# A change to a kernel

A Trainium2 kernel in raw Bass. Each change is traced through the code before it is run; then its result is given, and at the end why.

## The inputs

From the reference program:

~~~python
kernel_name = 'mk_decoder_preln_d2_seqx_r4_46f1f1'
~~~

The reference program's inputs, by name, type and shape:

~~~text
x: float32 [4, 512, 256]
ctx_1024: float32 [4, 1601, 256]
mask_BxSxS2_bk1: bool [4, 512, 1601]
L0_attn_W_qkv: float32 [256, 2048]
L0_attn_W_z: float32 [256, 1024]
L0_attn_W_b: float32 [256, 16]
L0_attn_W_a: float32 [256, 16]
L0_attn_dt_bias: float32 [16]
L0_attn_A_log: float32 [16]
L0_attn_conv_w: float32 [2048, 4]
L0_attn_norm_w: float32 [64]
L0_attn_W_out: float32 [1024, 256]
L0_xattn_Wq: float32 [256, 1024]
L0_xattn_bq: float32 [1024]
L0_xattn_Wk: float32 [256, 1024]
L0_xattn_bk: float32 [1024]
L0_xattn_Wv: float32 [256, 1024]
L0_xattn_bv: float32 [1024]
L0_xattn_Wo: float32 [1024, 256]
L0_xattn_bo: float32 [256]
L0_ffn_w1_w: float32 [1024, 256]
L0_ffn_w1_s: float32 [1024]
L0_ffn_w2_w: float32 [1024, 256]
L0_ffn_w2_s: float32 [1024]
L0_ffn_h1_w: float32 [1024, 1024]
L0_ffn_h1_s: float32 [1024]
L0_ffn_h2_w: float32 [1024, 1024]
L0_ffn_h2_s: float32 [1024]
L0_ffn_w3_w: float32 [256, 1024]
L0_ffn_w3_s: float32 [256]
L1_attn_ln1_g: float32 [256]
L1_attn_ln1_b: float32 [256]
L1_attn_W_in: float32 [256, 1024]
L1_attn_b_in: float32 [1024]
L1_attn_conv_w: float32 [512, 4]
L1_attn_conv_b: float32 [512]
L1_attn_W_xp: float32 [512, 48]
L1_attn_W_dt: float32 [16, 512]
L1_attn_b_dt: float32 [512]
L1_attn_A_log: float32 [512, 16]
L1_attn_D_skip: float32 [512]
L1_attn_W_out: float32 [512, 256]
L1_attn_b_out: float32 [256]
L1_attn_ln2_g: float32 [256]
L1_attn_ln2_b: float32 [256]
L1_attn_W_si: float32 [256, 256]
L1_attn_b_si: float32 [256]
L1_attn_gates: float32 [16, 3]
L1_attn_alpha: float32 [16]
L1_attn_W_so: float32 [256, 256]
L1_attn_b_so: float32 [256]
L1_xattn_W_q: float32 [256, 256]
L1_xattn_b_q: float32 [256]
L1_xattn_W_k: float32 [256, 256]
L1_xattn_b_k: float32 [256]
L1_xattn_W_v: float32 [256, 256]
L1_xattn_b_v: float32 [256]
L1_xattn_W_o: float32 [256, 256]
L1_xattn_b_o: float32 [256]
L1_ffn_router_w: float32 [8, 256]
L1_ffn_W1: float32 [8, 256, 1024]
L1_ffn_b1: float32 [8, 1024]
L1_ffn_W2: float32 [8, 1024, 256]
L1_ffn_b2: float32 [8, 256]
~~~

## The kernel

This version passes the check below. Parts that the changes do not touch are left out, as marked.

~~~python
from contextlib import ExitStack
import numpy as np
import concourse.bass as bass
from concourse import mybir
ALU = mybir.AluOpType
ACT = mybir.ActivationFunctionType
AX = mybir.AxisListType.X
F32 = mybir.dt.float32
F32R = mybir.dt.float32r
BF16 = mybir.dt.bfloat16
U8 = mybir.dt.uint8
I32 = mybir.dt.int32
P = 128
B, T, D = 4, 512, 256
DC = D // P
NT = B * T // P
TB = T // P
S2 = 1601
KT = -(-S2 // P)
SW = -(-S2 // 4)
LAST = S2 - (KT - 1) * P
NEG = -1.0e30
ds = bass.ds
class Scope:
    def __init__(self, nc, name):
        self.nc, self.name, self.stack, self.sems = nc, name, ExitStack(), []
    def __enter__(self):
        return self
    def __exit__(self, *failure):
        self.stack.close()
        if self.sems:
            self.nc.clear_and_free_semaphores(self.sems)
            self.nc.all_engine_barrier()
    def sb(self, name, shape, dt=F32):
        return self.stack.enter_context(self.nc.sbuf_tensor(f"{self.name}_{name}", shape, dt))
    def ps(self, name, shape, dt=F32):
        return self.stack.enter_context(self.nc.psum_tensor(f"{self.name}_{name}", shape, dt))
    def sem(self, name):
        self.sems.append(self.nc.alloc_semaphore(f"{self.name}_{name}"))
        return self.sems[-1]
    def block(self):
        return self.stack.enter_context(self.nc.Block())
class Chain:
    def __init__(self, eng, sem, per=0, base=0):
        self.eng, self.sem, self.per, self.n, self.turn, self.base = eng, sem, per, 0, 0, base
    def start(self, turn):
        assert self.n in (0, self.per), (self.n, self.per)
        self.turn, self.n = turn, 0
# ... lines 49 to 56 left out
        made = s.sem("made")
        loaded = s.sem("loaded")
        block = s.block()
        @block.gpsimd
        def _(pool):
            nc.gpsimd.memset(c.ident[:], 0.0).then_inc(made, 1)
            nc.gpsimd.memset(c.ones[:], 1.0).then_inc(made, 1)
            nc.gpsimd.memset(c.eps[:], 1e-5).then_inc(made, 1)
            pool.wait_ge(made, 1)
            nc.gpsimd.affine_select(out=c.ident[:], in_=c.ident[:], compare_op=ALU.not_equal, fill=1.0,
                                    base=0, pattern=[[-1, P]], channel_multiplier=1).then_inc(made, 1)
        @block.sync
        def _(sp):
            sp.dma_start(c.x[:], c.dram["x"]).then_inc(loaded, 16)
            sp.wait_ge(loaded, 16)
def layernorm(nc, c, name, src, dst, gain=None, shift=None, keep=None):
# ... lines 73 to 86 left out
        block = s.block()
        def rows(t):
            return keep[:, t, :] if keep is not None else xn[:, t // 4 % 2, t % 4, :]
# ... lines 90 to 108 left out
        def _(act):
            act.wait_ge(stats_ready, 1)
            nc.scalar.activation(std[:], mv[:, :, 1], ACT.Sqrt, bias=c.eps[:]).then_inc(std_ready, 1)
            for g in range(GROUPS):
                act.wait_ge(turned, g + 1)
                for d in range(DC):
                    last = nc.scalar.activation(dst[:, d, g * 512:(g + 1) * 512], turned_ps[g % 2][:, d, :], ACT.Identity,
                                                bias=shift[:, d:d + 1] if shift is not None else 0.0,
                                                scale=gain[:, d:d + 1] if gain is not None else 1.0)
                last.then_inc(copied, 1)
        @block.tensor
        def _(pe):
            for g in range(GROUPS):
                pe.wait_ge(xn_ready, g + 1)
                if g >= 2:
                    pe.wait_ge(copied, g - 1)
                for d in range(DC):
                    for t in range(4):
                        last = nc.tensor.transpose(turned_ps[g % 2][:, d, t * P:(t + 1) * P],
                                                   rows(4 * g + t)[:, d * P:(d + 1) * P], c.ident[:])
                last.then_inc(turned, 1)
HV, HK, DK = 16, 8, 64
# ... lines 131 to 149 left out
def gated_delta_net(nc, c):
    layernorm(nc, c, "gdn_ln", c.x, c.xnT)
    NM = 2 * HK * DK // P + HV * DK // P
    HG = HV // 4
    NZ = HV * DK // 512
    with Scope(nc, "gdn") as s:
# ... lines 156 to 194 left out
        S = s.sb("S", [P, 2, P])
# ... lines 196 to 210 left out
        loaded = s.sem("loaded")
# ... lines 212 to 261 left out
        s_ready = s.sem("s_ready")
# ... lines 263 to 271 left out
        block = s.block()
        LOADS = 10 * 16
# ... lines 274 to 276 left out
        PREP, TURN, DECAY, GRAM, FIRST = 1, 2, 3, 3, 5
# ... lines 278 to 290 left out
        def _(sp):
            for dst, src in ((wqkv, "wqkv"), (convw, "conv"), (wz, "wz"), (wba, "wba"), (levels, "levels"),
                             (upto, "upto"), (wout, "wout")):
                sp.dma_start(dst[:], c.dram[f"gdn_{src}"]).then_inc(loaded, 16)
            for dst, src in ((dt_bias, "dt_bias"), (neg_a, "A_log"), (norm_w, "norm")):
                sp.dma_start(dst[:], c.dram[f"gdn_{src}"].partition_broadcast(P)).then_inc(loaded, 16)
        @block.gpsimd
        def _(pool):
            nc.gpsimd.memset(eps[:], 1e-6).then_inc(ready0, 1)
            pool.wait_ge(loaded, LOADS)
            with pool.Fori(0, B) as b:
# ... lines 302 to 310 left out
                def gated(hg, ch):
                    at = (b * HG + hg) * TB + ch
# ... lines 313 to 339 left out
        def _(act):
# ... lines 341 to 343 left out
            with act.Fori(0, B) as b:
# ... lines 345 to 388 left out
                def decays(hg, ch):
                    at = (b * HG + hg) * TB + (ch + 1)
# ... lines 391 to 421 left out
        def _(dve):
# ... lines 423 to 427 left out
            with dve.Fori(0, B) as b:
# ... lines 429 to 440 left out
                heads = lambda v: v.unsqueeze(1).broadcast_to([P, TB, HV])
# ... lines 442 to 513 left out
                def group(hg, last_heads):
                    turn = b * HG + hg
                    for ch in range(TB):
                        at = turn * TB + (ch + 1)
                        X = XX[:, ch % 2]
                        for lv in range(1, LEVELS):
                            nxt = following(hg, ch, last_heads)
# ... lines 521 to 579 left out
        def _(pe):
            pe.wait_ge(loaded, LOADS)
            pe.sem_inc(o_copied, 1)
            with pe.Fori(0, B) as b:
# ... lines 584 to 620 left out
                def turn_keys(hg, ch, first=False):
                    at = (b * HG + hg) * TB + (ch + 1)
                    k = ch % 2
                    pe.wait_ge(prep_ready, at)
                    if not first:
                        pe.wait_ge(X0_ready, at - 1)
# ... lines 627 to 630 left out
                    pe.wait_ge(S_ready, at if first else at - 1)
                    nc.tensor.matmul(gps[:], c.ones[:], Ug[:], start=True, stop=True).then_inc(grow_ready, 1)
                def gram(hg, ch, first=False):
                    at = (b * HG + hg) * TB + (ch + 1)
                    T_ = kqT[:, ch % 2]
                    pe.wait_ge(kqT_ready, at)
                    pe.wait_ge(o_copied, at if first else at - 1)
                    low, high = slice(0, DK), slice(DK, 2 * DK)
                    nc.tensor.matmul(kps[:, 0], T_[low, 0, :], T_[low, 0:2, :], start=True, stop=True).then_inc(kk_low, 1)
                    pe.wait_ge(kk_low, at)
# ... lines 641 to 647 left out
                def group(hg, last_heads):
                    turn = b * HG + hg
                    for ch in range(TB):
                        k = ch % 2
                        at = turn * TB + (ch + 1)
                        M, X = Ms[k], XX[:, k]
                        pe.wait_ge(X0_ready, at)
                        for lv in range(1, LEVELS):
# ... lines 656 to 664 left out
                            nxt = following(hg, ch, last_heads)
# ... lines 666 to 682 left out
                        if nxt:
                            pe.wait_ge(dd_ready, at + 1)
                            pe.wait_ge(PT_ready, at + 1)
# ... lines 686 to 688 left out
                        pe.wait_ge(Tm_ready, at)
                        pe.wait_ge(B_ready, at)
# ... lines 691 to 694 left out
                        pe.wait_ge(U_ready, at)
                        pe.wait_ge(PT_ready, at)
# ... lines 697 to 703 left out
                        if ch < TB - 1:
# ... lines 705 to 707 left out
                            last.then_inc(s_ready, 1)
# ... lines 709 to 713 left out
                for half in range(2):
                    pe.wait_ge(on_ready, b * 2 + (half + 1))
                    for n in range(half * (OG // 2), (half + 1) * (OG // 2)):
                        if n >= 2:
                            pe.wait_ge(oT_copied, b * OG + (n - 1))
                        for k in range(4):
                            m, t = n % (OG // 2) * 2 + k // 2, half * (TB // 2) + k % 2
                            last = nc.tensor.transpose(proj[n % 2][:, k * P:(k + 1) * P], o[:, t, m * P:(m + 1) * P], c.ident[:])
# ... lines 722 to 730 left out
                stage_end(pe, b, 2)
HPG = 4
SP = 4 * SW
KW = 64
def lay_attention(name, a, rows, wq, bq, wk, bk, wv, bv, wo, bo, heads):
    d = wv.shape[1] // heads
    def twice(w):
        w = w.reshape(*w.shape[:-1], -1, KW)
        return np.concatenate([w, w], -1)
    n = wq.shape[1] // KW
    stacks = lambda w: rows(twice(w).reshape(D, n * P)).reshape(P, DC, n, P).transpose(2, 0, 1, 3)
    p = np.arange(P)[:, None]
    return {
        f"{name}_wqk": np.stack([stacks(wq), stacks(wk)], 2),
        f"{name}_bqk": np.stack([twice(bq).T, twice(bk).T], 1),
        f"{name}_member": (p % KW // d == np.arange(HPG)).astype(np.float32),
        f"{name}_wv": rows(wv),
        f"{name}_bv": bv,
        f"{name}_wo": np.concatenate([wo.reshape(heads, d, D).transpose(1, 0, 2)] * 2, 0),
        f"{name}_bo": bo,
    }
def lay_masked_attention(a, rows, cols):
    g = lambda n: a["L0_xattn_" + n]
    o = lay_attention("xa0", a, rows, g("Wq"), g("bq"), g("Wk"), g("bk"), g("Wv"), g("bv"), g("Wo"), g("bo"), 16)
    bytes_ = np.pad(a["mask_BxSxS2_bk1"].view(np.uint8).reshape(B, TB, P, S2), [(0, 0)] * 3 + [(0, SP - S2)],
# ... lines 756 to 769 stand in the diff
    NG = heads // HPG
    VW = 256
    MV = 2 * dk
    UN = HPG * TB
    PAIRS = UN // 2
    SCALE = float(dk) ** -0.5
    KC = [(n * 512, min(512, S2 - n * 512)) for n in range(-(-S2 // 512))]
    SWW = SW + SW % 2
    if wide_heads:
        KC = KC[:2] + KC[:1:-1]
    WIDE = 3 * SW + SWW
    G4 = [(g, min(g + 4, KT)) for g in range(0, KT, 4)]
    GN = len(G4)
    NPT = 1 if wide_heads else 2
    WB = 1
    NP = 1 + len(KC)
    with Scope(nc, name) as s:
        wv = s.sb("wv", [P, DC, heads * dk])
        wo = s.sb("wo", [MV, heads, D])
        bqk = s.sb("bqk", [P, 2, heads * dk // KW])
        bv = s.sb("bv", [P, heads * dk])
        bo = s.sb("bo", [P, D])
        ctxT = s.sb("ctxT", [P, DC, S2])
        wqk = s.sb("wqk", [P, WB, 2, DC, P])
        Vf = s.sb("Vf", [P, KT, VW])
        V = s.sb("V", [P, KT, HPG, 2, dk], F32R)
        Q = s.sb("Q", [P, 2, 2, T], F32R)
        K = s.sb("K", [P, 2 if wide_heads else NG, WIDE], F32R)
        prob = s.sb("prob", [P, 2, SP])
        PT = s.sb("PT", [P, NPT, 2, KT, 2, P], F32R)
# ... lines 800 to 804 left out
        share = s.sb("share", [MV, 2 * P])
        attT = s.sb("attT", [MV, HPG, T])
        if masked:
            mask8 = s.sb("mask8", [P, TB, SW], I32)
        mask = s.sb("mask", [P, TB if masked else 1, SP], BF16)
# ... lines 810 to 812 left out
        sps = s.ps("sps", [P, 4, 512])
        tps = [s.ps(f"tps{k}", [P, 4, P]) for k in range(2)]
        pv = s.ps("pv", [P, 512])
        proj = s.ps("proj", [P, 512])
        flat = [t[:].rearrange("p a b -> p (a b)") for t in tps]
        banks = [proj[:], *flat]
        loaded = s.sem("loaded")
        pad_ready = s.sem("pad_ready")
        ctx_loaded = s.sem("ctx_loaded")
# ... lines 822 to 833 left out
        s_ready = s.sem("s_ready")
        max_ready = s.sem("max_ready")
        neg_ready = s.sem("neg_ready")
        p_ready = s.sem("p_ready")
# ... lines 838 to 842 left out
        pv_ready = s.sem("pv_ready")
        share_ready = s.sem("share_ready")
        att_ready = s.sem("att_ready")
        out_ready = s.sem("out_ready")
        added = s.sem("added")
        based = s.sem("based")
        passed = s.sem("passed")
        block = s.block()
        LOADS = (5 if wide_heads else 6) * 16
# ... lines 852 to 859 left out
        def keys(kt):
            return P if kt < KT - 1 else LAST
        def chunk(n):
            return (0, T) if n == 0 else KC[n - 1]
# ... lines 864 to 883 left out
        VALUES = {place: kt for kt, place in enumerate(places)} if wide_heads else {}
# ... lines 885 to 891 left out
        def _(sp):
            for dst, src in ((bqk, "bqk"), (wv, "wv"), (wo, "wo")) + (() if wide_heads else ((member, "member"),)):
                sp.dma_start(dst[:], c.dram[f"{name}_{src}"]).then_inc(loaded, 16)
            for dst, src in ((bv, "bv"), (bo, "bo")):
                sp.dma_start(dst[:], c.dram[f"{name}_{src}"].partition_broadcast(P)).then_inc(loaded, 16)
            with sp.Fori(0, B) as b:
                sp.wait_ge(proj_ready, b * (SN * NP) + WAHEAD)
                sp.dma_start(ctxT[:], c.dram["ctxT"][ds(b, 1)].rearrange("a p c s -> (a p) c s")).then_inc(ctx_loaded, 16)
# ... lines 900 to 908 left out
        def _(act):
            act.wait_ge(loaded, LOADS)
            with act.Fori(0, B) as b:
                def high(gr, hh, n, bank):
                    stack, col = ((b * NG + gr) * HPG + hh, gr * HPG + hh) if wide_heads else (b * NG + gr, gr)
                    act.wait_ge(proj_ready, stack * NP + (n + 1 + WAHEAD))
                    seen(act)
                    k0, w = chunk(n)
                    dst = (K[:, hh % 2 if wide_heads else gr, k0:k0 + w] if n else
                           Q[:, hh % 2, 0, :] if wide_heads else qf[:, gr, :])
                    nc.scalar.activation(dst, bank[:, 0:w], ACT.Identity, bias=bqk[:, min(n, 1), ds(col, 1)]).then_inc(proj_hi, 1)
                def head_rows(gr, hh):
                    nc.scalar.activation(Q[:, hh % 2, 0, :], qf[:, ds(gr, 1), :].rearrange("p a t -> p (a t)"), ACT.Copy,
                                         scale=member[:, hh:hh + 1]).then_inc(q_hi, 1)
                def exps(gr, u):
                    e = u % 2
                    act.wait_ge(neg_ready, (b * NG + gr) * UN + (u + 1))
                    nc.scalar.activation(prob[:, e, :], prob[:, e, :], ACT.Exp, bias=neg[:, e:e + 1], scale=SCALE,
                                         accum_out=total[:, e:e + 1]).then_inc(p_ready, 1)
                def group(gr, last):
                    turn = b * NG + gr
                    def turned_high(u, g):
                        k0, k1 = G4[g]
# ... lines 932 to 945 left out
                    for u in range(UN):
                        hh, q = divmod(u, TB)
                        nxt = following(gr, u, last)
# ... lines 949 to 983 left out
        def _(dve):
# ... lines 985 to 992 left out
            with dve.Fori(0, B) as b:
# ... lines 994 to 1007 left out
                def low(gr, hh, n, bank):
                    stack, col = ((b * NG + gr) * HPG + hh, gr * HPG + hh) if wide_heads else (b * NG + gr, gr)
                    k0, w = chunk(n)
# ... lines 1011 to 1029 left out
                def row_max(gr, u):
                    e = u % 2
                    at = (b * NG + gr) * UN + (u + 1)
                    dve.wait_ge(s_ready, at)
                    seen(dve)
                    parts = lambda v: v.rearrange("p (n k) -> p n k", k=SW)
                    nc.vector.tensor_tensor_reduce(parts(prob[:, e, :]), sps[:, :, 0:SW], parts(mask[:, u % TB if masked else 0, :]),
                                                   1.0, -3.0e38, ALU.add, ALU.max, mx[:, e:e + 1]).then_inc(max_ready, 1)
                    dve.wait_ge(max_ready, at)
                    nc.vector.tensor_scalar(neg[:, e:e + 1], mx[:, e:e + 1], -SCALE, None, ALU.mult).then_inc(neg_ready, 1)
                def group(gr, last):
                    turn = b * NG + gr
                    def turned_low(u, g):
                        k0, k1 = G4[g]
# ... lines 1044 to 1060 left out
                    def add_output(number, half):
                        rows = c.x[:, ds(b * TB + half * (TB // 2), TB // 2), :]
                        dve.wait_ge(out_ready, turn * OUTS + (number + 1))
                        nc.vector.tensor_tensor(rows, rows, half_bank(half)[:].rearrange("p (t d) -> p t d", d=D), ALU.add
                                                ).then_inc(added, 1)
# ... lines 1066 to 1076 left out
                    for u in range(UN):
                        hh, q = divmod(u, TB)
                        nxt = following(gr, u, last)
# ... lines 1080 to 1125 left out
        def _(pe):
# ... lines 1127 to 1130 left out
            with pe.Fori(0, B) as b:
# ... lines 1132 to 1140 left out
                def project(gr, hh, n, bank):
                    stack = (b * NG + gr) * HPG + hh if wide_heads else b * NG + gr
# ... lines 1143 to 1147 left out
                    k0, w = chunk(n)
# ... lines 1149 to 1153 left out
                def scores(gr, u):
# ... lines 1155 to 1170 left out
                def group(gr, last_group):
                    turn = b * NG + gr
                    def turned(u, g):
                        k0, k1 = G4[g]
                        if g == 0:
                            pe.wait_ge(p_ready, turn * UN + (u + 1))
# ... lines 1177 to 1184 left out
                    def output(pair, kts, halves=0):
                        hh = pair // 2
                        if kts[0] == 0:
# ... lines 1188 to 1192 left out
                            else:
                                pe.wait_ge(att_ready, turn * PAIRS + pair)
# ... lines 1195 to 1200 left out
                        if kts[-1] == KT - 1:
                            nc.tensor.matmul(pv[0:MV, 2 * P:4 * P], c.ones[:, 0:MV],
                                             diag[:, pair % 2].rearrange("p a q -> p (a q)"),
                                             start=True, stop=True).then_inc(pv_ready, 1)
                    def out_product(number, half, members, tiles, pairs):
                        pe.wait_ge(added, turn * OUTS + (number - half + START))
                        if tiles and not half and not last_group:
                            pe.wait_ge(v_copied, (turn + 1) * KT + tiles)
                        pe.wait_ge(att_ready, turn * PAIRS + pairs)
                        seen(pe)
                        for t in range(TB // 2):
                            at = half * (TB // 2) + t
                            for hh in members:
                                last = nc.tensor.matmul(half_bank(half)[:, t * D:(t + 1) * D], attT[:, hh, at * P:(at + 1) * P],
                                                        wo[:, ds(gr * HPG + hh, 1), :].rearrange("p a d -> p (a d)"),
                                                        start=(hh == members[0]), stop=(hh == members[-1]))
                        last.then_inc(out_ready, 1)
                    for u in range(UN):
                        hh, q = divmod(u, TB)
                        nxt = following(gr, u, last_group)
                        def beside(place):
                            stack = (turn * HPG + hh + 1) * NP
                            if (hh, q, place) in VALUES and not last_group:
                                kt = VALUES[hh, q, place]
                                if kt:
                                    pe.wait_ge(v_copied, (turn + 1) * KT + kt)
                                if (q, place) == (3, "C") and hh:
                                    pe.wait_ge(added, turn * OUTS + (2 * hh - 1 + START))
                                if (q, place) == (0, "C"):
                                    pe.wait_ge(proj_lo, stack + 1)
                                if (q, place) == (2, "B"):
                                    pe.wait_ge(proj_lo, stack + 5)
                                seen(pe)
                                values(gr + 1, kt, proj)
                            if (q, place) in NEXT and next_head(gr, hh, last_group):
                                n = NEXT[q, place]
                                if n == 0:
                                    if not last_group and hh:
                                        pe.wait_ge(v_copied, (turn + 1) * KT + (VALUES[hh, 0, "A"] + 1))
                                    pe.wait_ge(added, turn * OUTS + (2 * max(hh - 1, 0) + START))
                                elif n == 2:
                                    pe.wait_ge(att_ready, turn * PAIRS + 2 * hh)
                                else:
                                    pe.wait_ge(proj_lo, stack + (n if n != 3 else 2))
                                    if n == 1 and not hh and not last_group:
                                        pe.wait_ge(v_copied, (turn + 1) * KT + 1)
                                seen(pe)
                                project(*next_head(gr, hh, last_group), n, bank_of(n))
                            if wide_heads and place == "A" and q % 2 == 0 and u >= 2:
                                if q == 2 and next_head(gr, hh, last_group):
                                    pe.wait_ge(proj_lo, stack + 3)
                                output(u // 2 - 1, range(KT), 2 * max(hh - 1, 0))
                            if not wide_heads and place != "C" and u >= 2:
                                n = u % 2 * 2 + (place == "B")
                                output(u // 2 - 1, range(KT * n // 4, KT * (n + 1) // 4))
                            if hh >= 1 and (q, place) in OUT:
                                half = OUT[q, place]
                                out_product((hh - 1) * 2 + half, half, [hh - 1], VALUES.get((hh, 2, "B"), -1) + 1, 2 * hh + half)
                        if nxt:
                            scores(*nxt)
# ... lines 1261 to 1267 left out
                    output(PAIRS - 1, range(KT), OUTS - 2)
                    for half in range(2):
                        out_product(OUTS - 2 + half, half, [HPG - 1] if wide_heads else list(range(HPG)), KT if wide_heads else 0,
# ... lines 1271 to 1273 left out
                if wide_heads:
                    done = 0
                    for n in range(NP):
                        if n >= 1:
                            pe.wait_ge(proj_lo, b * (SN * NP) + n)
                            seen(pe)
                        project(0, 0, n, proj)
                        upto = KT * (n + 1) // NP
                        for kt in range(done, upto):
                            if kt >= 2:
                                pe.wait_ge(v_copied, b * (NG * KT) + (kt - 1))
                                seen(pe)
                            values(0, kt, flat[kt % 2])
                        done = upto
                    pe.wait_ge(v_copied, b * (NG * KT) + KT)
                    pe.wait_ge(proj_lo, b * (SN * NP) + NP)
                else:
                    for kt in range(KT):
                        if kt >= 2:
                            pe.wait_ge(v_copied, b * KT + (kt - 1))
                            seen(pe)
                        values(0, kt, flat[kt % 2])
                    pe.wait_ge(v_copied, b * KT + KT)
                    seen(pe)
                    for m in range(NG * NP):
                        if m >= 3:
                            pe.wait_ge(proj_lo, b * (NG * NP) + (m - 2))
                            seen(pe)
                        project(m // NP, 0, m % NP, banks[m % 3])
                    pe.wait_ge(proj_lo, b * (NG * NP) + NG * NP)
# ... lines 1304 to 1309 stand in the diff
    g = lambda n: a["L0_ffn_" + n]
    o = {f"ffn_{n}": rows(g(n + "_w").T) for n in ("w1", "w2", "h1", "h2", "w3")}
    o.update({f"ffn_{n}_s": cols(g(n + "_s")) for n in ("w1", "w2", "h1", "h2")})
    o["ffn_w3_s"] = g("w3_s")
    return o
def ternary_mlp(nc, c):
    layernorm(nc, c, "ffn_ln", c.x, c.xnT)
    NB = B * T // 512
    NT4 = 512 // P
    with Scope(nc, "ffn") as s:
        names = ("w1", "w2", "h1", "h2", "w3")
        w = {n: s.sb(n, list(c.dram[f"ffn_{n}"].shape)) for n in names}
        sc = {n: s.sb(n + "_s", [P, MH]) for n in names[:4]}
        w3_s = s.sb("w3_s", [P, D])
        gate = s.sb("gate", [P, 2, 512])
        hid = [s.sb(f"hid{k}", [P, MH, 512]) for k in range(3)]
        scaled = s.sb("scaled", [P, 2, D])
        up = [s.ps(f"up{k}", [P, 512]) for k in range(2)]
        lin = [s.ps(f"lin{k}", [P, 512]) for k in range(2)]
        mid = [s.ps(f"mid{k}", [P, 512]) for k in range(2)]
        low = [s.ps(f"low{k}", [P, 512]) for k in range(2)]
        loaded = {n: s.sem(n + "_loaded") for n in names}
        scales = s.sem("scales")
        up_ready = s.sem("up_ready")
        gate_ready = s.sem("gate_ready")
# ... lines 1335 to 1340 left out
        block = s.block()
        SCALES = 5 * 16
        @block.sync
        def _(sp):
            for n in ("w1", "w2", "h1", "h2"):
                sp.dma_start(sc[n][:], c.dram[f"ffn_{n}_s"]).then_inc(scales, 16)
            sp.dma_start(w3_s[:], c.dram["ffn_w3_s"].partition_broadcast(P)).then_inc(scales, 16)
            for n in names:
                sp.dma_start(w[n][:], c.dram[f"ffn_{n}"]).then_inc(loaded[n], 16)
# ... lines 1350 to 1460 left out
        loaded = s.sem("loaded")
        block = s.block()
        @block.sync
        def _(sp):
            sp.dma_start(ln[:], c.dram["scan_ln"]).then_inc(loaded, 16)
            sp.wait_ge(loaded, 16)
def scan_channels(nc, c, xa):
    with Scope(nc, "scan") as s:
# ... lines 1469 to 1501 left out
        loaded = s.sem("loaded")
# ... lines 1503 to 1537 left out
        block = s.block()
        LOADS = 12 * 16
# ... lines 1540 to 1547 left out
        def _(sp):
            for dst, src in ((win, "win"), (b_in, "bin"), (convw, "conv"), (conv_b, "conv_b"), (wxp, "wxp"), (wdt, "wdt"),
                             (b_dt, "bdt"), (neg_a, "A_log"), (skip, "skip"), (wout, "wout"), (pick, "pick")):
                sp.dma_start(dst[:], c.dram[f"scan_{src}"]).then_inc(loaded, 16)
            sp.dma_start(b_out[:], c.dram["scan_bout"].partition_broadcast(P)).then_inc(loaded, 16)
# ... lines 1553 to 1704 left out
        def _(pe):
# ... lines 1706 to 1709 left out
            with pe.Fori(0, B) as b:
# ... lines 1711 to 1727 left out
                def spread(e, k, turn):
                    dst, sem = ((B_ps, B_spread), (C_ps, C_spread))[e]
                    pe.wait_ge(pick_ready, turn + 1)
                    pe.sem_inc(passed, 1)
                    nc.tensor.matmul(dst[k][:], picked[:, k, e, :], parts[:], start=True, stop=True).then_inc(sem, 1)
                def add_up(k, first):
                    for m in range(CC):
                        last = nc.tensor.matmul(y_ps[m][:], c.ident[:], hC[:, k, m, :], start=first, stop=True,
                                                skip_group_check=True)
                    last.then_inc(summed, 1)
# ... lines 1738 to 1789 left out
        loaded = s.sem("loaded")
        ready0 = s.sem("ready0")
        based = s.sem("based")
# ... lines 1793 to 1804 left out
        block = s.block()
        LOADS = 6 * 16
        START = 1
        at = lambda o: up[:, :, o:o + T]
        @block.sync
        def _(sp):
            for dst, src in ((wsi, "wsi"), (b_si, "bsi"), (gates, "gates"), (alpha, "alpha"), (wso, "wso")):
                sp.dma_start(dst[:], c.dram[f"wave_{src}"]).then_inc(loaded, 16)
            sp.dma_start(b_so[:], c.dram["wave_bso"].partition_broadcast(P)).then_inc(loaded, 16)
# ... lines 1814 to 1913 left out
NE = 8
CAPACITY = -(-B * T * 5 // (NE * 4))
ST = -(-CAPACITY // P)
# ... lines 1917 to 1949 left out
        before = s.sb("before", [P, 2 * B * T])
        logits = s.sb("logits", [P, NT, NE])
        top = s.sb("top", [P, NT])
# ... lines 1953 to 1971 left out
        loaded = s.sem("loaded")
        l_ready = s.sem("l_ready")
        less_ready = s.sem("less_ready")
# ... lines 1975 to 1986 left out
        block = s.block()
        @block.sync
        def _(sp):
            for dst, src in ((router, "router"), (order, "order"), (before, "before")):
                sp.dma_start(dst[:], c.dram[f"moe_{src}"]).then_inc(loaded, 16)
            sp.dma_start(b1[:], c.dram["moe_b1"]).then_inc(w_loaded, 16)
            sp.dma_start(b2[:], c.dram["moe_b2"][:, 0]).then_inc(w_loaded, 16)
            sp.dma_start(w1[:], c.dram["moe_w1"][0]).then_inc(w_loaded, 16)
            sp.dma_start(w2[:], c.dram["moe_w2"][0]).then_inc(w_loaded, 16)
# ... lines 1996 to 2133 left out
        loaded = s.sem("loaded")
# ... lines 2135 to 2146 left out
        block = s.block()
# ... lines 2148 to 2154 left out
        def _(sp):
            sp.dma_start(b1[:], c.dram["moe_b1"]).then_inc(loaded, 16)
            sp.dma_start(numbers[:], c.dram["moe_nth"]).then_inc(loaded, 16)
            def expert(i, k, last):
                e = i * 2 + k
                sp.wait_ge(out_ready, e * ST + ST)
                sp.dma_start(w1[:, k], c.dram["moe_w1"][ds(e + 1, 1)].rearrange("a p c m -> (a p) c m")).then_inc(w_loaded[k], 16)
                sp.dma_start(w2[:, k], c.dram["moe_w2"][ds(e + 1, 1)].rearrange("a p c m -> (a p) c m")).then_inc(w_loaded[k], 16)
                sp.dma_start(b2[:, k], c.dram["moe_b2"][:, ds(e + 1, 1)].rearrange("a e d -> a (e d)")).then_inc(w_loaded[k], 16)
            by_experts(sp, expert)
        @block.scalar
        def _(act):
            def take(e):
                act.wait_ge(gathered, e * 2 + 2)
                for d in range(DC):
                    last = nc.scalar.activation(own[:, d, :], own_ps[d][:, 0:CAPACITY], ACT.Copy)
                last.then_inc(own_ready, 1)
# ... lines 2172 to 2266 left out
        slot = s.sb("slot", [P, len(tiles)])
        sits = s.sb("sits", [P, 2, len(tiles), 512], F32R)
        back = [s.ps(f"back{t}", [P, 512]) for t in range(2 * NT4)]
        loaded = s.sem("loaded")
        sits_ready = s.sem("sits_ready")
        rows_ready = s.sem("rows_ready")
        block = s.block()
        @block.sync
        def _(sp):
            sp.dma_start(slot[:], c.dram["moe_slot"]).then_inc(loaded, 16)
# ... lines 2277 to 2295 left out
        def _(pe):
            with pe.Fori(0, NB // 2) as i:
                for k in range(2):
                    pe.wait_ge(sits_ready, i * 2 + (k + 1))
                    for t in range(NT4):
                        for j, n in tiles:
                            for part in range(2):
                                y = (yhi, ylo)[part]
                                last = nc.tensor.matmul(back[k * NT4 + t][:, 0:D], sits[0:n, k, j, t * P:(t + 1) * P], y[0:n, j, :],
                                                        start=(j == 0 and part == 0), stop=(j == len(tiles) - 1 and part == 1))
                        last.then_inc(rows_ready, 1)
# ... lines 2307 to 2309 left out
        block = s.block()
        @block.sync
        def _(sp):
            sp.dma_start(c.dram["out"], c.x[:]).then_inc(stored, 16)
            sp.wait_ge(stored, 16)
class Core:
    def __init__(self, dram):
        self.dram = dram
LAYERS = [gated_delta_net, masked_attention, ternary_mlp, selective_scan, full_attention, experts]
def program(nc, dram, layers=LAYERS):
# ... lines 2320 to 2322 left out
        c.xnT = stack.enter_context(nc.sbuf_tensor("xnT", [P, DC, B * T], F32))
        c.ident = stack.enter_context(nc.sbuf_tensor("ident", [P, P], F32))
# ... lines 2325 to 2332 left out
    heads = lambda v, h: v.reshape(h, -1).T
    twice = lambda v: np.concatenate([v, v], 0)
    cols = lambda v: v.reshape(-1, P).T
    rows = lambda w: w.reshape(-1, P, w.shape[-1]).transpose(1, 0, 2)
# ... lines 2337 to 2352 left out
    dram = {k: nc.dram_tensor(f"in_{k}", v.shape, mybir.dt.from_np(v.dtype), kind="ExternalInput").ap()
            for k, v in arrays.items()}
# ... lines 2355 to 2358 left out
~~~

## The check

Each version is built for the chip and then run in the instruction-level simulator with its race detector on. The run must end, and the outputs must be finite and agree with the reference within bounds. A version can fail by a data race, a semaphore race, a deadlock, NaN or inf, wrong values, a read of memory that it has not written, or a refusal by the build. The simulator fills memory that was never written with NaN and refuses most reads of bytes that still belong to an earlier tile.

## Change 1, to the kernel above

~~~diff
--- before.py
+++ after.py
@@ -756,14 +756,8 @@
                     constant_values=1)
     o["mask"] = bytes_.view(np.int32)
     return o
-def lay_full_attention(a, rows, cols):
-    g = lambda n: a["L1_xattn_" + n]
-    return lay_attention("xa1", a, rows, g("W_q").T, g("b_q"), g("W_k").T, g("b_k"), g("W_v").T, g("b_v"),
-                         g("W_o").T, g("b_o"), 16)
 def masked_attention(nc, c):
     attention(nc, c, "xa0", heads=16, dk=64, masked=True)
-def full_attention(nc, c):
-    attention(nc, c, "xa1", heads=16, dk=16, masked=False)
 def attention(nc, c, name, heads, dk, masked):
     layernorm(nc, c, f"{name}_ln", c.x, c.xnT)
     wide_heads = dk == KW
@@ -1304,6 +1298,346 @@
                 seen(pe)
                 scores(0, 0)
                 by_groups(pe, group)
+FH = 16
+FD = D // FH
+FQ = 32
+FJ = P // FQ
+FG = FH // FJ
+DEN = FD
+KEYS = [(n * 512, min(512, S2 - n * 512)) for n in range(-(-S2 // 512))]
+KB = [(0, 401), (401, 400), (801, 400), (1201, 400)]
+NKB = len(KB)
+def lay_full_attention(a, rows, cols):
+    g = lambda n: a["L1_xattn_" + n]
+    def spread(w):
+        o = np.zeros((w.shape[0], FG, FJ, FQ), np.float32)
+        o[..., :FD] = w.reshape(w.shape[0], FG, FJ, FD)
+        return o.reshape(w.shape[0], FG * P)
+    bk = spread(g("b_k")[None]).reshape(FG, FJ, FQ)
+    bk[..., DEN] = 1.0
+    sums = np.zeros((FJ, FQ, FJ, FQ), np.float32)
+    for j in range(FJ):
+        sums[j, DEN, j] = 1.0
+    return {
+        "fa_wq": rows(spread(g("W_q").T)), "fa_wk": rows(spread(g("W_k").T)),
+        "fa_bqk": np.stack([spread(g("b_q")[None]).reshape(FG, P).T, bk.reshape(FG, P).T], 1),
+        "fa_wv": rows(g("W_v").T), "fa_bv": g("b_v"),
+        "fa_wo": spread(g("W_o")).reshape(D, FG, P).transpose(2, 1, 0), "fa_bo": g("b_o"),
+        "fa_sums": sums.reshape(P, P),
+    }
+def full_attention(nc, c):
+    layernorm(nc, c, "fa_ln", c.x, c.xnT)
+    SCALE = float(FD) ** -0.5
+    UNITS = [(b, g) for b in range(B) for g in range(FG)]
+    LAST_UNIT = len(UNITS) - 1
+    CHUNKS = FJ * TB * NKB
+    MAX_SLOTS = KT - 2
+    LESS_SLOT, SUMS_SLOT, OUT_SLOTS = KT - 2, 1, (4, 5)
+    RING = 3
+    with Scope(nc, "fa") as s:
+        wq = s.sb("wq", [P, DC, FG * P])
+        wk = s.sb("wk", [P, DC, FG * P])
+        bqk = s.sb("bqk", [P, 2, FG])
+        wv = s.sb("wv", [P, DC, D])
+        bv = s.sb("bv", [P, D])
+        wo = s.sb("wo", [P, FG, D])
+        bo = s.sb("bo", [P, D])
+        sums = s.sb("sums", [P, P])
+        ctxT = s.sb("ctxT", [P, DC, S2])
+        K = s.sb("K", [P, 2, FG, S2])
+        Q = s.sb("Q", [P, 2, FG, T])
+        Qm = s.sb("Qm", [P, 2, T])
+        V = s.sb("V", [P, 2, KT, FH, FD + 1])
+        part = s.sb("part", [P, TB, FJ, NKB])
+        top = s.sb("top", [P, TB, FJ])
+        less = s.sb("less", [P, TB, FJ, FQ])
+        prob = s.sb("prob", [P, 2, FJ, T])
+        raw = s.sb("raw", [P, T])
+        share = s.sb("share", [P, T])
+        att = s.sb("att", [P, FG, T])
+        sps = [s.ps(f"sps{j}", [P, T]) for j in range(FJ)]
+        pv = s.ps("pv", [P, T])
+        ring = [s.ps(f"ring{k}", [P, 512]) for k in range(RING)]
+        loaded = s.sem("loaded")
+        ctx_loaded = s.sem("ctx_loaded")
+        made = s.sem("made")
+        based = s.sem("based")
+        ring_ready = s.sem("ring_ready")
+        ring_free = s.sem("ring_free")
+        top_ready = s.sem("top_ready")
+        less_ready = s.sem("less_ready")
+        s_ready = s.sem("s_ready")
+        p_ready = s.sem("p_ready")
+        pv_ready = s.sem("pv_ready")
+        raw_ready = s.sem("raw_ready")
+        share_ready = s.sem("share_ready")
+        att_ready = s.sem("att_ready")
+        block = s.block()
+        LOADS = 8 * 16
+        MADE = 3
+        PIECES = [("Q", 0, 0)] + [("K", 0, n) for n in range(len(KEYS))] + [("V", 0, kt) for kt in range(KT)]
+        for g in range(1, FG):
+            PIECES += [("Q", g, 0)] + [("K", g, n) for n in range(len(KEYS))]
+        FIRST = 1 + len(KEYS)
+        def keys(kt):
+            return P if kt < KT - 1 else LAST
+        def chunks_of(slot):
+            return range(CHUNKS * min(slot, MAX_SLOTS) // MAX_SLOTS, CHUNKS * min(slot + 1, MAX_SLOTS) // MAX_SLOTS)
+        def first_chunks(n):
+            rest = len(PIECES) - FIRST
+            return range(CHUNKS * n // rest, CHUNKS * (n + 1) // rest)
+        def chunk_at(i):
+            return i % FJ, i // FJ // NKB, i // FJ % NKB
+        def piece_of(u, slot):
+            b, g = UNITS[u]
+            n = (g - 1) * KT + slot
+            return n if b + 1 < B and g >= 1 and n < len(PIECES) else None
+        def ends(u):
+            return UNITS[u][1] == FG - 1
+        turn = {}
+        def take(*use):
+            turn[use] = len(turn)
+        for n in range(len(PIECES)):
+            take("piece", 0, n)
+            for i in first_chunks(n - FIRST) if n >= FIRST else ():
+                take("chunk", 0, i)
+        take("less", 0)
+        for u, (b, g) in enumerate(UNITS):
+            for slot in range(KT):
+                for i in chunks_of(slot) if u < LAST_UNIT else ():
+                    take("chunk", u + 1, i)
+                if slot == LESS_SLOT and u < LAST_UNIT:
+                    take("less", u + 1)
+                if piece_of(u, slot) is not None:
+                    take("piece", b + 1, piece_of(u, slot))
+                if slot == SUMS_SLOT and u:
+                    take("sums", u - 1)
+                if slot in OUT_SLOTS and u and ends(u - 1):
+                    take("out", b - 1, OUT_SLOTS.index(slot))
+        take("sums", LAST_UNIT)
+        for half in range(2):
+            take("out", B - 1, half)
+        def bank(*use):
+            return ring[turn[use] % RING]
+        @block.sync
+        def _(sp):
+            for dst, src in ((wq, "wq"), (wk, "wk"), (bqk, "bqk"), (wv, "wv"), (wo, "wo"), (sums, "sums")):
+                sp.dma_start(dst[:], c.dram[f"fa_{src}"]).then_inc(loaded, 16)
+            for dst, src in ((bv, "bv"), (bo, "bo")):
+                sp.dma_start(dst[:], c.dram[f"fa_{src}"].partition_broadcast(P)).then_inc(loaded, 16)
+            sp.dma_start(ctxT[:], c.dram["ctxT"][0]).then_inc(ctx_loaded, 16)
+            for b in range(1, B):
+                sp.wait_ge(ring_ready, turn["piece", b - 1, len(PIECES) - 1] + 1)
+                sp.dma_start(ctxT[:], c.dram["ctxT"][b]).then_inc(ctx_loaded, 16)
+        @block.gpsimd
+        def _(pool):
+            nc.gpsimd.memset(less[:], 0.0).then_inc(made, 1)
+            nc.gpsimd.memset(V[:, :, :, :, FD:], 1.0).then_inc(made, 1)
+            pool.wait_ge(loaded, LOADS)
+            nc.gpsimd.tensor_tensor(c.x[:], c.x[:], bo[:].unsqueeze(1).broadcast_to([P, NT, D]), ALU.add).then_inc(based, 1)
+        @block.scalar
+        def _(act):
+            def exps(u, kt):
+                n = keys(kt)
+                for j in range(FJ):
+                    at = (u * KT + kt) * FJ + j
+                    act.wait_ge(s_ready, at + 1)
+                    nc.scalar.activation(prob[0:n, kt % 2, j, :], sps[j][0:n, :], ACT.Exp, scale=SCALE).then_inc(p_ready, 1)
+            def take_output(u):
+                act.wait_ge(pv_ready, u + 1)
+                if u:
+                    act.wait_ge(att_ready, u)
+                nc.scalar.activation(raw[:], pv[:], ACT.Copy).then_inc(raw_ready, 1)
+            for u in range(len(UNITS)):
+                for kt in range(KT):
+                    exps(u, kt)
+                    if kt == 0 and u:
+                        take_output(u - 1)
+            take_output(LAST_UNIT)
+        @block.vector
+        def _(dve):
+            def free(ins, *use):
+                ins.then_inc(ring_free, 1)
+            def await_turn(*use):
+                dve.wait_ge(ring_ready, turn[use] + 1)
+            def piece(b, n):
+                what, g, m = PIECES[n]
+                await_turn("piece", b, n)
+                src = bank("piece", b, n)
+                if what == "V":
+                    rows = keys(m)
+                    ins = nc.vector.tensor_tensor(V[0:rows, b % 2, m, :, 0:FD], src[0:rows, 0:D].rearrange("p (h d) -> p h d", d=FD),
+                                                  bv[0:rows, :].rearrange("p (h d) -> p h d", d=FD), ALU.add)
+                elif what == "Q":
+                    ins = nc.vector.tensor_scalar(Q[:, b % 2, g, :], src[:], bqk[:, 0, g:g + 1], None, ALU.add)
+                else:
+                    k0, w = KEYS[m]
+                    ins = nc.vector.tensor_scalar(K[:, b % 2, g, k0:k0 + w], src[:, 0:w], bqk[:, 1, g:g + 1], None, ALU.add)
+                ins.then_inc(ring_free, 1)
+            def chunk(u, i):
+                j, t, n = chunk_at(i)
+                await_turn("chunk", u, i)
+                nc.vector.tensor_reduce(part[:, t, j, n:n + 1], bank("chunk", u, i)[:, 0:KB[n][1]], AX, ALU.max
+                                        ).then_inc(ring_free, 1)
+            def row_max(u):
+                dve.wait_ge(ring_free, turn["chunk", u, CHUNKS - 1] + 1)
+                nc.vector.tensor_reduce(top[:].rearrange("p t j -> p (t j)"), part[:].rearrange("p t j n -> p (t j) n"), AX, ALU.max
+                                        ).then_inc(top_ready, 1)
+                dve.wait_ge(top_ready, u + 1)
+                nc.vector.tensor_scalar(less[:, :, :, DEN], top[:], -1.0, None, ALU.mult).then_inc(less_ready, 1)
+            def shift(u):
+                b, g = UNITS[u]
+                await_turn("less", u)
+                nc.vector.tensor_tensor(Qm[:, u % 2, :], bank("less", u)[:], Q[:, b % 2, g, :], ALU.add).then_inc(ring_free, 1)
+            def scale(u):
+                await_turn("sums", u)
+                nc.vector.reciprocal(share[:], bank("sums", u)[:]).then_inc(ring_free, 1)
+                dve.wait_ge(ring_free, turn["sums", u] + 1)
+                nc.vector.tensor_tensor(att[:, UNITS[u][1], :], raw[:], share[:], ALU.mult).then_inc(att_ready, 1)
+            def add_output(b, half):
+                rows = c.x[:, b * TB + half * 2:b * TB + half * 2 + 2, :]
+                await_turn("out", b, half)
+                nc.vector.tensor_tensor(rows, rows, bank("out", b, half)[:].rearrange("p (t d) -> p t d", d=D), ALU.add
+                                        ).then_inc(ring_free, 1)
+            nc.vector.memset(pv[:], 0.0).then_inc(made, 1)
+            dve.wait_ge(loaded, LOADS)
+            dve.wait_ge(made, MADE)
+            for n in range(len(PIECES)):
+                piece(0, n)
+                for i in first_chunks(n - FIRST) if n >= FIRST else ():
+                    chunk(0, i)
+            row_max(0)
+            shift(0)
+            dve.wait_ge(based, 1)
+            for u, (b, g) in enumerate(UNITS):
+                for slot in range(KT):
+                    if u < LAST_UNIT:
+                        for i in chunks_of(slot):
+                            chunk(u + 1, i)
+                        if slot == MAX_SLOTS - 1:
+                            row_max(u + 1)
+                        if slot == LESS_SLOT:
+                            shift(u + 1)
+                    if piece_of(u, slot) is not None:
+                        piece(b + 1, piece_of(u, slot))
+                    if slot == SUMS_SLOT and u:
+                        scale(u - 1)
+                    if slot in OUT_SLOTS and u and ends(u - 1):
+                        add_output(b - 1, OUT_SLOTS.index(slot))
+            scale(LAST_UNIT)
+            for half in range(2):
+                add_output(B - 1, half)
+        @block.tensor
+        def _(pe):
+            def await_bank(*use):
+                if turn[use] >= RING:
+                    pe.wait_ge(ring_free, turn[use] - RING + 1)
+            def piece(b, n):
+                what, g, m = PIECES[n]
+                await_bank("piece", b, n)
+                if n == 0:
+                    pe.wait_ge(ctx_loaded, b * 16 + 16)
+                dst = bank("piece", b, n)
+                for k in range(DC):
+                    if what == "V":
+                        rows = keys(m)
+                        last = nc.tensor.matmul(dst[0:rows, 0:D], ctxT[:, k, m * P:m * P + rows], wv[:, k, :],
+                                                start=(k == 0), stop=(k == DC - 1))
+                    elif what == "Q":
+                        last = nc.tensor.matmul(dst[:], wq[:, k, g * P:(g + 1) * P], c.xnT[:, k, b * T:(b + 1) * T],
+                                                start=(k == 0), stop=(k == DC - 1))
+                    else:
+                        k0, w = KEYS[m]
+                        last = nc.tensor.matmul(dst[:, 0:w], wk[:, k, g * P:(g + 1) * P], ctxT[:, k, k0:k0 + w],
+                                                start=(k == 0), stop=(k == DC - 1))
+                last.then_inc(ring_ready, 1)
+            def chunk(u, i):
+                b, g = UNITS[u]
+                j, t, n = chunk_at(i)
+                k0, w = KB[n]
+                if i == 0:
+                    pe.wait_ge(ring_free, turn["piece", b, PIECES.index(("K", g, len(KEYS) - 1))] + 1)
+                await_bank("chunk", u, i)
+                rows = slice(j * FQ, (j + 1) * FQ)
+                nc.tensor.matmul(bank("chunk", u, i)[:, 0:w], Q[rows, b % 2, g, t * P:(t + 1) * P], K[rows, b % 2, g, k0:k0 + w],
+                                 start=True, stop=True).then_inc(ring_ready, 1)
+            def turn_less(u):
+                pe.wait_ge(less_ready, u + 1)
+                await_bank("less", u)
+                for t in range(TB):
+                    last = nc.tensor.transpose(bank("less", u)[:, t * P:(t + 1) * P], less[:, t].rearrange("p j r -> p (j r)"),
+                                               c.ident[:])
+                last.then_inc(ring_ready, 1)
+            def scores(u, kt, j):
+                b, g = UNITS[u]
+                n = keys(kt)
+                at = (u * KT + kt) * FJ + j
+                if kt == 0 and j == 0:
+                    pe.wait_ge(ring_free, turn["less", u] + 1)
+                if at >= FJ:
+                    pe.wait_ge(p_ready, at - FJ + 1)
+                rows = slice(j * FQ, (j + 1) * FQ)
+                nc.tensor.matmul(sps[j][0:n, :], K[rows, b % 2, g, kt * P:kt * P + n], Qm[rows, u % 2, :],
+                                 start=True, stop=True).then_inc(s_ready, 1)
+            def output(u, kt):
+                b, g = UNITS[u]
+                n = keys(kt)
+                if kt == 0 and u:
+                    pe.wait_ge(raw_ready, u)
+                pe.wait_ge(p_ready, (u * KT + kt) * FJ + FJ)
+                for j in range(FJ):
+                    last = nc.tensor.matmul(pv[j * FQ:j * FQ + FD + 1, :], V[0:n, b % 2, kt, g * FJ + j, :], prob[0:n, kt % 2, j, :],
+                                            start=(kt == 0), stop=(kt == KT - 1))
+                if kt == KT - 1:
+                    last.then_inc(pv_ready, 1)
+            def add_up(u):
+                pe.wait_ge(raw_ready, u + 1)
+                await_bank("sums", u)
+                nc.tensor.matmul(bank("sums", u)[:], sums[:], raw[:], start=True, stop=True).then_inc(ring_ready, 1)
+            def out_product(b, half):
+                pe.wait_ge(att_ready, (b + 1) * FG)
+                await_bank("out", b, half)
+                for t in range(2):
+                    at = (half * 2 + t) * P
+                    for g in range(FG):
+                        last = nc.tensor.matmul(bank("out", b, half)[:, t * D:(t + 1) * D], att[:, g, at:at + P], wo[:, g, :],
+                                                start=(g == 0), stop=(g == FG - 1))
+                last.then_inc(ring_ready, 1)
+            pe.wait_ge(loaded, LOADS)
+            pe.wait_ge(made, MADE)
+            for n in range(len(PIECES)):
+                piece(0, n)
+                for i in first_chunks(n - FIRST) if n >= FIRST else ():
+                    chunk(0, i)
+            turn_less(0)
+            for j in range(FJ):
+                scores(0, 0, j)
+            for u, (b, g) in enumerate(UNITS):
+                for slot in range(KT):
+                    ahead = list(chunks_of(slot)) if u < LAST_UNIT else []
+                    nxt = (u, slot + 1) if slot + 1 < KT else (u + 1, 0) if u < LAST_UNIT else None
+                    for j in range(FJ):
+                        if nxt and nxt != (u + 1, 0):
+                            scores(*nxt, j)
+                        if j < len(ahead):
+                            chunk(u + 1, ahead[j])
+                    for i in ahead[FJ:]:
+                        chunk(u + 1, i)
+                    if slot == LESS_SLOT and u < LAST_UNIT:
+                        turn_less(u + 1)
+                    if piece_of(u, slot) is not None:
+                        piece(b + 1, piece_of(u, slot))
+                    if nxt == (u + 1, 0):
+                        for j in range(FJ):
+                            scores(*nxt, j)
+                    if slot == SUMS_SLOT and u:
+                        add_up(u - 1)
+                    if slot in OUT_SLOTS and u and ends(u - 1):
+                        out_product(b - 1, OUT_SLOTS.index(slot))
+                    output(u, slot)
+            add_up(LAST_UNIT)
+            for half in range(2):
+                out_product(B - 1, half)
 DH = 1024
 MH = DH // P
 def lay_ternary_mlp(a, rows, cols):
~~~

### Trace

1. Hunks in order.
   - Hunk 1 removes the old `lay_full_attention` and the two-line `full_attention` wrapper. The shared `attention` stays for `masked_attention`.
   - Hunk 2 adds constants, a new `lay_full_attention` (the `fa_*` arrays) and a new `full_attention`. That adds SBUF tensors `wq` to `att`, PSUM `sps[0..3]`, `pv` and `ring[0..2]`, and 14 semaphores. A table `turn` numbers every use of the three ring banks. There are five engine programs: SP loads, Pool memsets and bias, ACT `exps`/`take_output`, DVE `piece`/`chunk`/`row_max`/`shift`/`scale`/`add_output`, and PE for all matmuls.

2. Space. PSUM: 4 + 1 + 3 = 8 banks of 2 KiB, exactly the eight that exist. SBUF per partition: `K` is 2*4*1601*4 = 51232, `V` is 2*13*16*17*4 = 28288, `Q` and `prob` are 16384 each, `ctxT` is 12808. With the smaller tensors the scope is 160776 bytes. `c.x` and `xnT` add 32768 and the small constants about 1 KiB, so near 194600 against about 212992. It fits with room.

3. Layout. `spread` places head g*4+j at rows j*32..j*32+15 of group g, and row 16 (`DEN`) is spare. `bk[..., DEN] = 1.0` makes row 16 of `K` equal to 1. Row 16 of `Q` is 0, and `shift` adds the transposed `less`, whose column 16 is minus the maximum. So `scores` gives q.k - max. `V[..., FD:]` is set to 1, so `pv` row 16 of each quadrant holds the denominator. `sums` copies that row over its quadrant. Rows 17 to 31 of `pv` come from `nc.vector.memset(pv[:], 0.0)`, so `raw` reads written bytes. `reciprocal` sees positive sums only. The values are sound in intent.

4. Are `turn` numbers matched by issue order? KEYS has 4 entries, so `PIECES` has 1+4+13+15 = 33. The table orders each slot as chunks, less (slot 11), piece, sums (slot 1), out (slots 4, 5). PE issues in that order, and so does DVE. Each use gives one `ring_ready` and one `ring_free`. Turn 3 waits `ring_free >= 1`, which is the release of turn 0. A bank is therefore rewritten only after its reader. Chunk slices: slot 0 is 0..4, slot 5 is 29..33, slot 10 is 58..63, slot 11 is empty. `row_max` at slot 10 comes after chunk 63. This closes on the counts.

5. Row tiles. Chunks for different j use different row groups, and the Trainium skill's PSUM page warns about two row tiles writing one bank together. Reuse of a ring bank waits on `ring_free`. `scores` writes `sps[j]`, one bank per row group. In `output` the four matmuls share `pv`, but in four column quadrants with 17 columns each, and `start` clears only the written quadrant. These places close.

6. Batch buffers. `piece(b+1, n)` runs for g = 1 (0..12), g = 2 (13..25) and g = 3 (26..32), into parity (b+1)%2. Its predecessor b-1 in `K` and `V` was last read by PE before that piece's matmuls, and DVE waits on `ring_ready` for them; in `Q` it was last read by `shift` on DVE, whose `ring_free` PE had waited for in `scores`. `ctxT` is reloaded only after `turn["piece", b - 1, 32] + 1`. `Qm[:, u % 2]` is rewritten after the `less` transposes of u, which follow all scores of u-2 on PE. All hold.

7. Output chain. `take_output(u)` waits `pv_ready` u+1 and `att_ready` u before it rewrites `raw`. `output(u, 0)` waits `raw_ready` u before restarting `pv`. `scale` waits on the sums bank, then on its own reciprocal. `out_product(b, ...)` waits `att_ready` (b+1)*4, which DVE reaches at slot 1, while PE asks at slot 4. There is no cycle, since `scores(u, 0)` is issued before the `raw_ready` wait.

8. `prob` has two slots, chosen by `kt % 2`. The writer is `prob[0:n, kt % 2, j, :]` in `exps`, whose only wait is `act.wait_ge(s_ready, at + 1)`. The reader is `output`. Does `s_ready` imply that the old reader is finished?
   - First trips: PE issues `scores(0,0)`, then at slot 0 `scores(0,1)` and `output(0,0)`, then at slot 1 `scores(0,2)` and `output(0,1)`. `exps(0,2)` rewrites slot 0 after `scores(0,2)`, which follows `output(0,0)` on PE. The tensor page says matmuls complete in program order, so this is ordered.
   - Middle: `exps(0,7)` writes slot 1 after `scores(0,7)`, issued at PE slot 6, after `output(0,5)`. Ordered.
   - Unit boundary: KT = 13, so kt = 12 uses slot 0, and the next unit's kt = 0 also uses slot 0. The parity does not alternate across units.

9. The boundary on PE. At u = 0, slot 12, `nxt` is (1, 0). The branch `if nxt == (u + 1, 0):` issues `scores(1, 0, j)` for j = 0..3, and `output(0, 12)` is the last call of the slot. With at = 52 + j, each score waits `p_ready >= 49 + j`, which only says that `exps(0, 12)` has finished. The first score then increments `s_ready` to 53.

10. The boundary on ACT. After `exps(0, 12)` comes `exps(1, 0)`: wait `s_ready >= 53`, then write `prob[0:128, 0, 0, :]`. `output(0, 12)` reads `prob[0:65, 0, j, :]`, the same bytes, and is issued after all four scores. Does another wait hold ACT back? `take_output(0)` with its `pv_ready` wait comes after `exps(1, 0)`, since it is called when `kt == 0 and u` after `exps(u, kt)`. The four increments of `s_ready` all precede `output(0, 12)` on PE and say nothing of it. Nothing orders the write after the read.

11. Can PE's own wait order it otherwise? `output(0, 12)` waits `p_ready >= 52`, already met by `exps(0, 12)`. So unit 1's Exp on j = 0 and the `pv` matmul on j = 0 are free to run in either order. The same holds at all 15 unit boundaries. Where the Exp lands first, the last 65 keys would also be weighted with another unit's probabilities.

12. Weighing. The ring, `raw`, `Qm` and `V` are ordered by traced waits, the space fits, and no deadlock was found. The `prob` slot shared by kt = 12 and the following kt = 0 is an unordered ACT write against a PE read, first met at the end of unit 0 and present on every schedule. Wrong values would be a consequence, but the race detector should report the unordered pair first.

Verdict before the run: it fails with a data race (chance of passing: 4 in 100).

### Result

The version failed with a data race.

~~~text
RaceCondition: Single-core race (core 0)
WRITE(fa_prob) without proper synchronization with prior op READ(fa_prob) which is PE instruction #18843, but this WRITE is only synchronized with PE instructions through #18839.
Prior Instruction I-16791 :  PE Matmult wait:S[fa_p_ready]>=52 out=[dt.float32@fa_pv_set:[[512, 17], [1, 512]]] in=[dt.float32@fa_prob_set:[[4096, 65], [1, 512]], dt.float32@fa_V_set+3264:[[7072, 65], [1, 17]]] start_tensor_calc=False stop_tensor_calc=True tile_size=(128, 32) tile_position=(0, 0) 
Current Instruction I-12149 : ACT Activation wait:S[fa_s_ready]>=53 out=[dt.float32@fa_prob_set:[[4096, 128], [1, 512]]] in=[dt.float32@fa_sps0_set:[[512, 128], [1, 512]], 0, 0.25, 0] func=ActivationFunctionType.Exp  update:S[fa_p_ready]++1
~~~

## Trying a fix

Steps 8 to 11 found this fault: the ACT Exp that waits `fa_s_ready` >= 53 is `exps(1, 0)` for j = 0, and PE #18843, reading 65 rows, is `output(0, 12)`. A repair must give the two different `prob` slots; numbering slots by `u * KT + kt` does so.

~~~diff
--- before.py
+++ after.py
@@ -1443,5 +1443,5 @@
                     at = (u * KT + kt) * FJ + j
                     act.wait_ge(s_ready, at + 1)
-                    nc.scalar.activation(prob[0:n, kt % 2, j, :], sps[j][0:n, :], ACT.Exp, scale=SCALE).then_inc(p_ready, 1)
+                    nc.scalar.activation(prob[0:n, (u * KT + kt) % 2, j, :], sps[j][0:n, :], ACT.Exp, scale=SCALE).then_inc(p_ready, 1)
             def take_output(u):
                 act.wait_ge(pv_ready, u + 1)
@@ -1587,5 +1587,5 @@
                 pe.wait_ge(p_ready, (u * KT + kt) * FJ + FJ)
                 for j in range(FJ):
-                    last = nc.tensor.matmul(pv[j * FQ:j * FQ + FD + 1, :], V[0:n, b % 2, kt, g * FJ + j, :], prob[0:n, kt % 2, j, :],
+                    last = nc.tensor.matmul(pv[j * FQ:j * FQ + FD + 1, :], V[0:n, b % 2, kt, g * FJ + j, :], prob[0:n, (u * KT + kt) % 2, j, :],
                                             start=(kt == 0), stop=(kt == KT - 1))
                 if kt == KT - 1:
~~~

With KT = 13 the slots now alternate over the boundary. `exps(1, 0)` takes slot 1, last read by `output(0, 11)`, which PE issues before `scores(1, 0, j)`. `exps(1, 1)` takes slot 0 after `scores(1, 1, j)`, which follows `output(0, 12)`. Writer and reader use the same expression, and no space, wait or count changes. The remaining risk is a second fault in the new code that this early race hid, such as wrong values; the other buffers trace as ordered. Chance of passing: 87 in 100.

The patched version passed the check.

The run confirms the repair under this check and, with it, the forecast; it was not run on a chip. It cures the fault: with 13 tiles a unit, the index over all units never gives two successive tiles one slot. It adds no wait and gives up nothing of the change, since the boundary scores still come before `output(u, 12)`. Calling `output` before them would also order the pair, but give up that order of issue. So "A repair must give the two different `prob` slots" was too strict: ordering the Exp after the read is a repair too.

## Why change 1 failed

The rule, from the Trainium skill's overview, is that engines run in parallel and only semaphores order them. Inside a unit `scores(u, kt + 2)` follows `output(u, kt)` on PE, so the `s_ready` wait covers the old reader; at the boundary it does not. A chip can be harmed: where the Exp lands first, the matmul weighs the last 65 keys with another unit's probabilities (not run).

The trace in hindsight. The verdict was right. Step 8 decided it with "The parity does not alternate across units", and steps 10 and 11 hold.

Step 9 is false in one phrase: each score's wait "only says that `exps(0, 12)` has finished". The count 49 + j says that for j = 3 alone, at 52; 49 means that only the first of its four Exps is done. The finding does not rest on it.

The other numbers recount: 160776 bytes, 33 pieces, chunk ranges 0..4, 29..33 and 58..63, 15 boundaries. The patched version keeps the ring, `raw` and `Qm` waits, and the check shows no fault in them.

To carry over. Where a two-slot buffer is indexed by an inner loop counter and the next outer turn's producer may start before the last consumer is done, check whether the trip count is even (with more slots, a multiple of their number); with an odd count the last and the next first trip share a slot.
